# A change to a kernel

A Trainium2 kernel in raw Bass. Each change is traced through the code before it is run; then its result is given, and at the end why.

## The inputs

From the reference program:

~~~python
kernel_name = 'mk_gnn_resnorm_d4_gnn_r64_8f796e'
~~~

The reference program's inputs, by name, type and shape:

~~~text
x: float32 [100000, 32]
src: int32 [25000]
dst: int32 [25000]
edge_attr_3: float32 [25000, 3]
edge_attr_5: float32 [25000, 5]
edge_type_86: int32 [25000]
edge_weight: float32 [25000]
edge_weight1: float32 [25000, 1]
L0_gnn_W: float32 [32, 32]
L0_gnn_b: float32 [32]
L0_gnn_gamma: float32 [32]
L0_gnn_beta: float32 [32]
L1_gnn_weight: float32 [16, 32, 32]
L1_gnn_w_comp: float32 [86, 16]
L1_gnn_self_loop_weight: float32 [32, 32]
L1_gnn_A1_w: float32 [32, 32]
L1_gnn_A1_b: float32 [32]
L1_gnn_A2_w: float32 [32, 32]
L1_gnn_A2_b: float32 [32]
L1_gnn_rel_emb: float32 [86, 32]
L3_gnn_W: float32 [6, 8, 8]
~~~

## The kernel

This version passes the check below. Parts that the changes do not touch are left out, as marked.

~~~python
from contextlib import ExitStack
import concourse.bass as bass
from concourse import mybir
N, E, D = 100000, 25000, 32
BLOCKS, TILES = 4, 7
BLOCK = TILES * 32
CHUNK = BLOCKS * BLOCK
CHUNKS = -(-E // CHUNK)
PAIRS = CHUNKS // 2
PT = 2 * TILES
PAIR = 2 * CHUNK
RING = 2
ROUNDS = PAIRS // RING
# ... lines 14 to 19 left out
BASES, RELS = 16, 86
SH = 9
PLANES = 6 + SH
# ... lines 23 to 26 left out
DSTEPS = 2 * PAIRS
DSTRIDE = (N - 128 * DK) // (DSTEPS - 1)
assert (N - 128 * DK) % (DSTEPS - 1) == 0 and CHUNKS == 2 * RING * ROUNDS and LEFT * STATK == N - STATS * 128 * STATK
# ... lines 30 to 33 left out
CUR, Q1, Q2, CO, QW = 0, 32, 64, 96, 112
def at(n):
    return slice(n, n + 1) if isinstance(n, int) else bass.ds(n, 1)
def whole(t):
    return t[tuple([slice(None)] * len(t.shape))]
def build(nc, x, src, dst, attr3, attr5, etype, ew, ew1, bgb_in, w_gcn, w2, w4, wq, relc, wcat, cg, wt,
# ... lines 40 to 43 left out
    with ctx:
        def sb(name, shape, dt=fp32):
            return ctx.enter_context(nc.sbuf_tensor(name, shape, dt))
        def sem(name):
            return ctx.enter_context(nc.semaphore(name))
        Z = sb("Z", [128, PAIRS, PT, 2 * D])
        P = sb("P", [128, PAIRS, PT, D])
# ... lines 51 to 57 left out
        scal = sb("scal", [128, PLANES, PAIRS, PT])
        srcs, dsts, degree, ends, weight, home = (scal[:, k] for k in range(6))
        dinv = sb("dinv", [128, PAIRS, PT])
        dis = sb("dis", [128, PAIRS, PT])
        endinv = sb("endinv", [128, PAIRS, PT])
        minus = sb("minus", [128, PAIRS, PT])
        norm2 = sb("norm2", [128, PAIRS, PT])
        i_src = sb("i_src", [128, PAIRS, PT], i32)
        i_dst = sb("i_dst", [128, PAIRS, PT], i32)
        i_aug = sb("i_aug", [128, PAIRS, PT], i32)
        i_out = sb("i_out", [128, PAIRS, PT], i32)
        i_ptr = sb("i_ptr", [128, PAIRS, PT], i32)
        i_home = sb("i_home", [128, PAIRS, PT], i32)
        idx2 = sb("idx2", [128, RING, PT], i32)
        trow = sb("trow", [128, PAIRS, PT, 4])
# ... lines 73 to 77 left out
        left = planes[:, 3 * PLANES * BLOCK:3 * PLANES * BLOCK + 7 * PAIRS * PT].rearrange("p (k c t) -> p k c t", k=7, t=PT)
# ... lines 79 to 81 left out
        cgs = wide[0:D, 0:6 * D * SH].rearrange("p (k f n) -> p k f n", k=6, f=D)
        bs2 = wide[0:D, 6 * D * SH:7 * D * SH].rearrange("p (f n) -> p f n", n=SH)
        by_rows = wide[0:ROWS, 7 * D * SH:]
# ... lines 85 to 92 left out
        oh = wide[:, 0:PAIR].rearrange("p (h e) -> p h e", h=2)
        types = wide[:, PAIR:2 * PAIR].bitcast(i32)
        prod = wide[:, 2 * PAIR:2 * PAIR + 4 * D * BASES].rearrange("p (q k n) -> p q k n", q=2, k=2)
        wide2 = sb("wide2", [128, PAIR + PT * (QW + D)])
        stx = wide2[:, 0:2 * STATK * D].rearrange("p (q k f) -> p q k f", q=2, f=D)
        sta = wide2[:, 2 * STATK * D:2 * STATK * (D + AUG)].rearrange("p (q k f) -> p q k f", q=2, f=AUG)
        fx = wide2[:, 0:PAIR].rearrange("p (q e) -> p q e", q=2)
        pz = wide2[:, PAIR:PAIR + PT * 2 * D].rearrange("p (t f) -> p t f", f=2 * D)
        cur = wide2[:, PAIR:PAIR + 2 * PT * D].rearrange("p (q t f) -> p q t f", q=2, f=D)
        qs = wide2[:, PAIR + 2 * PT * D:PAIR + PT * (QW + D)].rearrange("p (t f) -> p t f", f=QW - D)
# ... lines 103 to 116 left out
        ob = sb("ob", [128, PT, D])
        ca = sb("ca", [128, PT, BASES])
# ... lines 119 to 132 left out
        wqs = sb("wqs", [128, QW])
        relcs = sb("relcs", [128, D + BASES])
        wcs = sb("wcs", [128, D * BASES])
        relno = sb("relno", [128, 1])
        wts = sb("wts", [32, 6, D])
        bs = sb("bs", [128, D, SH])
        bank = [ctx.enter_context(nc.psum_tensor(f"bank{i}", [128, 512], fp32)) for i in range(8)]
        G = bank[7][0:32, 0:D + 1]
# ... lines 141 to 150 left out
        staged = each("staged", "D T A R O1 O2 O3 H")
        used = each("used", "A O1 O2 O3")
        stored = each("stored", "B R O1 O2 O3")
        turned = each("turned", "B R H")
        fx_set = each("fx_set", "B R H")
        var_set = each("var_set", "B R O3 H")
        std_set = each("std_set", "B R O3 H")
        gathered = {n: [sem(f"gathered_{n}{j}") for j in range(RING)] for n in "D T A R O1 O2 O3 H".split()}
        scattered = [sem(f"scattered{j}") for j in range(RING)]
        tabled = {n: [sem(f"tabled_{n}{j}") for j in range(RING)] for n in "B R O1 O2 O3".split()}
        (copied_a, gram_set, gram_used, pz_set, bn_out, bn_used, types_in, types_read, q_set, q_out, q_used, dot_set, tanh_set,
         xb_set_r, xb_used_r, xb_set_h, xb_used_h, rows_set) = (sem(n) for n in (
             "copied_a gram_set gram_used pz_set bn_out bn_used types_in types_read q_set q_out q_used dot_set tanh_set "
             "xb_set_r xb_used_r xb_set_h xb_used_h rows_set").split())
# ... lines 165 to 173 left out
        def hold(eng, semaphore, value, passed=None):
            if isinstance(value, int):
                if value > 0:
                    eng.wait_ge(semaphore, value)
            else:
                eng.wait_ge(semaphore, value)
                if passed is not None:
                    eng.sem_inc(passed, 1)
        def last(c):
            return isinstance(c, int) and c >= PAIRS
# ... lines 184 to 187 left out
        turns = ((bank[0], bank[1]), (bank[6], bank[7]))
# ... lines 189 to 191 left out
        def _(sp):
            for t, a in ((idn, ident), (own, own_in), (bown, own_blocks), (relno, relno_in), (wg, w_gcn), (w2s, w2), (w4s, w4), (wqs, wq),
                         (relcs, relc), (wcs, wcat), (cgs, cg), (wts, wt), (bgb, bgb_in.unsqueeze(0).broadcast_to([128, 3, D]))):
# ... lines 195 to 216 left out
            def load_stat(q, n0, parts):
                rows = x[n0:n0 + parts * STATK] if isinstance(n0, int) else x[bass.ds(n0, parts * STATK)]
                sp.dma_start(stx[0:parts, q], rows.rearrange("(p k) f -> p k f", k=STATK)).then_inc(stx_in[q], 16)
            def store_stat(q, n0, parts):
                rows = aug[n0:n0 + parts * STATK] if isinstance(n0, int) else aug[bass.ds(n0, parts * STATK)]
# ... lines 222 to 236 left out
            def store_table(name, table, c, j, rows):
                hold(sp, stored[name], c + 1)
                view = table.rearrange("(c p t) f -> c p t f", p=128, t=PT)[at(c)]
                sp.dma_start(view.rearrange("c p t f -> (c p) t f"), rows).then_inc(tabled[name][j], 16)
            def dense_rows(t, k):
                n = 128 * DK
                v = t[k * DSTRIDE:k * DSTRIDE + n] if isinstance(k, int) else t[bass.ds(k * DSTRIDE, n)]
                return v.rearrange("(p k) f -> p (k f)", k=DK)
            def dense_store(k):
                hold(sp, d_set, k + 1)
                sp.dma_start(dense_rows(out, k), do_).then_inc(d_out, 16)
            def dense_load(k):
                hold(sp, d_y, k)
                sp.dma_start(dx, dense_rows(x, k)).then_inc(d_in, 16)
            def b_round(r):
                for j in range(RING):
                    c = RING * r + j
                    store_table("B", tab_b, c, j, chunk(Z, c, D))
            rounds(sp, b_round)
            def load_types(c):
                n = min(PAIR, E - c * PAIR) if isinstance(c, int) else PAIR
                row = etype[c * PAIR:c * PAIR + n] if isinstance(c, int) else etype[bass.ds(c * PAIR, n)]
                hold(sp, types_read, c)
                sp.dma_start(types[:, 0:n], row.unsqueeze(0).broadcast_to([128, n])).then_inc(types_in, 16)
            def r_round(r):
                for j in range(RING):
                    c = RING * r + j
                    if not last(c + 1):
                        load_types(c + 1)
                    store_table("R", tab_r, c, j, chunk(Z, c, D))
            load_types(0)
            rounds(sp, r_round)
            dense_load(0)
            for name, table, first in (("O1", tab_o1, 0), ("O2", tab_o2, PAIRS)):
                def o_round(r, name=name, table=table, first=first):
                    for j in range(RING):
                        store_table(name, table, RING * r + j, j, ob[:, :, :])
                        k = first + RING * r + j
                        dense_store(k)
                        if not (isinstance(k, int) and k == DSTEPS - 1):
                            dense_load(k + 1)
                rounds(sp, o_round)
            def o3_round(r):
                for j in range(RING):
                    c = RING * r + j
                    store_table("O3", tab_o3, c, j, chunk(Z, c, D))
            rounds(sp, o3_round)
            sp.wait_ge(d_out, 16 * DSTEPS)
        @block.gpsimd
        def _(pool):
            def gather(name, table, rows, c, j, width=D):
                hold(pool, staged[name], c + 1, pool_passed)
                for t in range(PT):
                    nc.gpsimd.indirect_dma_start(
                        slot[:, j, t, 0:width], None, table, bass.IndirectOffsetOnAxis(ap=idx[:, j, t:t + 1], axis=0),
                        bounds_check=rows - 1, oob_is_err=False).then_inc(gathered[name][j], 16)
                if name == "R":
                    for t in range(PT):
                        nc.gpsimd.indirect_dma_start(
                            slot[:, j, t, D:2 * D], None, table, bass.IndirectOffsetOnAxis(ap=idx2[:, j, t:t + 1], axis=0),
                            bounds_check=rows - 1, oob_is_err=False).then_inc(gathered[name][j], 16)
            def gathers(name, table, rows, width=D):
                def body(r):
                    for j in range(RING):
                        gather(name, table, rows, RING * r + j, j, width)
                rounds(pool, body)
            gathers("D", x, N)
            for q in range(2):
                pool.wait_ge(aug_out[q], 16 * ((STATS + 2 - q) // 2))
# ... lines 306 to 317 left out
            for name, prev, table in (("R", "B", tab_b), ("O1", "R", tab_r), ("O2", "O1", tab_o1), ("O3", "O2", tab_o2)):
                for q in range(2):
                    pool.wait_ge(tabled[prev][q], 16 * PAIRS // 2)
                gathers(name, table, ROWS * BLOCK)
            for q in range(2):
                pool.wait_ge(tabled["O3"][q], 16 * PAIRS // 2)
            pool.wait_ge(d_out, 16 * DSTEPS)
# ... lines 325 to 330 left out
            def h_round(r):
                for j in range(RING):
                    c = RING * r + j
                    gather("H", tab_o3, ROWS * BLOCK, c, j)
                    if not (isinstance(c, int) and c == 0):
                        scatter(c - 1, (j - 1) % RING)
            rounds(pool, h_round)
            scatter(PAIRS - 1, (PAIRS - 1) % RING)
# ... lines 339 to 341 left out
        def _(act):
# ... lines 343 to 367 left out
            def a_round(r):
                for j in range(RING):
# ... lines 370 to 372 left out
                    if not last(c + RING):
# ... lines 374 to 378 left out
            def root(name, c, n=2 * PT):
                hold(act, var_set[name], c + 1)
                nc.scalar.activation(ystd[:, 0:n], yvar[:, 0:n], ACT.Sqrt, bias=eps[:, 0:1], scale=1.0 / D).then_inc(std_set[name], 1)
            def evacuate(name, c, h, k):
                a, b = turns[h]
                hold(act, turned[name], c + 1)
                copy(fx[0:k, h, 0:512], a[0:k, :])
                copy(fx[0:k, h, 512:CHUNK], b[0:k, 0:CHUNK - 512]).then_inc(fx_set[name], 1)
            act.wait_ge(bn_set, 1)
            def fetch_b(c):
                hold(act, turned["B"], 2 * c)
                copy(pz[:, :, 0:D], chunk(Z, c, 0, D))
                copy(pz[:, :, D:], chunk(P, c, 0, D)).then_inc(pz_set, 1)
                for h in range(2):
                    hold(act, bn_out, 2 * c + h - 1)
                    evacuate("B", 2 * c + h, h, 2 * D)
            fetch_b(0)
            def b_round(r):
                for j in range(RING):
                    c = RING * r + j
                    if not last(c + 1):
                        fetch_b(c + 1)
                    root("B", c)
            rounds(act, b_round)
            act.wait_ge(stored["B"], PAIRS)
            def stage_r(c, j):
                copy(idx2[:, j, :], col(i_home, c))
                stage("R", c, j, Z, i_ptr)
            for c in range(RING):
                stage_r(c, c)
            def fetch_r(c, j):
# ... lines 410 to 417 stand in the diff
                        copy(cur[:, j, TILES * h + lo:TILES * h + hi], q[:, :, 0:D])
                        op = copy(qs[:, TILES * h + lo:TILES * h + hi], q[:, :, D:])
                    op.then_inc(q_out, 1)
                hold(act, dot_set, c + 1)
                nc.scalar.activation(att[:, 1], att[:, 0], ACT.Tanh).then_inc(tanh_set, 1)
            fetch_r(0, 0)
            def r_round(r):
                for j in range(RING):
                    c = RING * r + j
                    if not last(c + RING):
                        hold(act, turned["R"], 2 * c + 2)
                        stage_r(c + RING, j)
                    if not last(c + 1):
                        hold(act, stored["R"], c)
# ... lines 432 to 452 stand in the diff
                    stage(name, c, c, rows, i_ptr)
# ... lines 454 to 466 stand in the diff
                stage("H", c, c, Z, i_ptr)
            def fetch_h(c):
                for h in range(2):
                    hold(act, xb_set_h, TILES * (2 * c + h - 1))
                    evacuate("H", 2 * c + h, h, D)
            fetch_h(0)
            def h_round(r):
                for j in range(RING):
                    c = RING * r + j
# ... lines 476 to 484 stand in the diff
            v = nc.vector
            def settle():
                v.drain()
            v.memset(whole(bs), 0.0)
            for t, value in ((bdst, FAR), (bprev, FAR), (bnext, FAR), (bsrc, 0)):
                v.memset(t[:, :], value)
            for t, value in ((planes[:, 0:2 * PLANES * BLOCK], 0.0), (by_rows[:, 0:12 * BLOCK], 0.0), (brow, 0.0), (zer, 0.0), (ones, 1.0), (eps[:, 0:1], EPS),
                             (eps[:, 1:2], EPS * EPS), (slot, 0.0), (trow, 0.0), (sta, 0.0)):
                v.memset(whole(t), value)
            settle()
            v.memset(bprev[0:1, 0:1], -1)
            v.memset(sta[:, :, :, D:D + 1], 1.0)
            v.memset(sta[:, :, :, D + 2:D + 3], float(NOWHERE))
            settle()
            v.memset(run[:, 0:1], 0.0).then_inc(cleared, 1)
            dve.wait_ge(blocks_in, 16 * 17)
            v.tensor_tensor(bcont, bdst[:, :], bprev[:, :], ALU.is_equal)
            v.tensor_tensor(bp[:, 3], bdst[:, :], bnext[:, :], ALU.not_equal)
            v.tensor_copy(bp[:, 0], bsrc[:, :])
            v.tensor_copy(bp[:, 1], bdst[:, :])
            v.tensor_copy(bp[:, 7:10], raw3.rearrange("p (e k) -> p k e", k=3))
            v.tensor_copy(bp[:, 10:15], raw5.rearrange("p (e k) -> p k e", k=5))
            settle()
            v.tensor_tensor_scan(bsum, bcont, bp[:, 4], 0.0, ALU.mult, ALU.add)
# ... lines 509 to 522 left out
            v.tensor_copy(brow[0:1, 0, 0:ROWS], bank[6][0:1, 0:ROWS])
            v.tensor_copy(brow[0:1, 1, 0:ROWS], bank[6][0:1, 128:128 + ROWS])
            v.tensor_copy(brow[0:1, 3, 0:ROWS], bank[6][0:1, 256:256 + ROWS])
            v.tensor_copy(brow[0:1, 4, 0:ROWS], bank[6][0:1, 384:384 + ROWS])
# ... lines 527 to 532 left out
            v.tensor_copy(bcarry[:, :], bank[6][0:ROWS, 256:258])
# ... lines 534 to 539 left out
            for h in range(2):
                v.tensor_copy(scal[:, :, :, TILES * h:TILES * (h + 1)].rearrange("p k c t -> p k t c"),
                              raw.rearrange("p (k t c) -> p k t c", k=PLANES, t=TILES)[:, :, :, h:CHUNKS:2])
# ... lines 543 to 572 left out
                v.tensor_copy(idx[:, j, :], col(i_dst, c)).then_inc(staged["D"], 1)
            for c in range(RING):
                stage_d(c, c)
            def d_round(r):
                for j in range(RING):
                    c = RING * r + j
                    hold(dve, gathered["D"][j], GATHER * (r + 1))
                    v.tensor_copy(chunk(Z, c, D), slot[:, j, :, 0:D])
                    settle()
                    if not last(c + RING):
                        stage_d(c + RING, j)
            rounds(dve, d_round)
            def t_round(r):
                for j in range(RING):
                    c = RING * r + j
                    hold(dve, gathered["T"][j], GATHER * r)
                    v.tensor_copy(tslot[:, j], trow[:, at(c)].rearrange("p c t f -> p (c t) f"))
                    v.tensor_copy(idx[:, j, :], col(i_aug, c)).then_inc(staged["T"], 1)
            rounds(dve, t_round)
            for k in range(6):
                w_ = over(wts[:, k], SH)
                v.tensor_tensor(bs[0:D] if k == 0 else bs2, cgs[:, k], w_, ALU.mult)
                settle()
                if k:
                    v.tensor_tensor(bs[0:D], bs[0:D], bs2, ALU.add)
# ... lines 598 to 608 stand in the diff
                n = 2 * BLOCKS
                ends_ = through[:, c * n:(c + 1) * n] if isinstance(c, int) else through[:, bass.ds(c * n, n)]
                v.tensor_tensor_scan(run[:, 1:n + 1], ends_, blk[:, :], run[:, 0:1], ALU.mult, ALU.add)
                settle()
                for q in range(BLOCKS):
# ... lines 614 to 625 stand in the diff
            v.memset(gr, 1.0)
            settle()
            dve.wait_ge(masks_in, 16 * (2 * BLOCKS + 1))
            def a_round(r):
                for j in range(RING):
                    c = RING * r + j
                    hold(dve, gathered["A"][j], GATHER * (r + 1))
                    s = slot[:, j]
                    v.tensor_tensor(sw[:, :], col(weight, c), s[:, :, D], ALU.mult)
                    v.tensor_tensor(col(norm2, c), col(weight, c), s[:, :, D + 1], ALU.mult)
                    v.tensor_copy(col(i_ptr, c), s[:, :, D + 2])
                    v.tensor_tensor(msg2[:, :, :], chunk(Z, c, D), over(col(endinv, c)), ALU.mult)
                    settle()
                    v.tensor_tensor(msg[:, :, :], s[:, :, 0:D], over(sw[:, :]), ALU.mult)
                    settle()
                    v.tensor_tensor(msg[:, :, :], msg[:, :, :], msg2[:, :, :], ALU.add).then_inc(used["A"], 1)
                    settle()
                    sum_runs(c)
                    v.tensor_tensor(msg2[:, :, :], agg[:, :, :], over(col(dinv, c)), ALU.mult)
                    settle()
                    v.tensor_copy(chunk(P, c), msg2[:, :, :])
                    hold(dve, gram_used, c)
                    v.tensor_copy(gr[:, 0, :, 0:D], msg2[:, :, :])
                    v.tensor_copy(gr[:, 1, :, 0:D], chunk(Z, c, D))
                    v.tensor_tensor(gl[:, 0], msg2[:, :, :], over(col(ends, c)), ALU.mult)
# ... lines 651 to 657 left out
            v.tensor_scalar(st[:, 0], bank[6][:, 0:D], 1.0 / N, None, ALU.mult)
            v.tensor_tensor(vv[:, :], bank[6][0:32, 64:64 + D], wg[:, :], ALU.mult).then_inc(vv_set, 1)
            dve.wait_ge(square_done, 1)
            v.tensor_scalar(st[:, 1], bank[6][:, 128:128 + D], 1.0 / N, None, ALU.mult)
# ... lines 662 to 686 left out
            v.memset(fx[64:128], 0.0)
            settle()
            v.memset(fx[64:65], 1.0)
# ... lines 690 to 707 left out
            def b_round(r):
                for j in range(RING):
                    c = RING * r + j
                    for h in range(2):
                        hold(dve, bn_out, 2 * c + h + 1)
                        e = slice(h * PT, (h + 1) * PT)
                        v.scalar_tensor_tensor(y[:, e], bank[2 + h][:, 0:PT * D].rearrange("p (n f) -> p n f", f=D), 0.0, pairs(c)[:, e],
# ... lines 715 to 719 left out
            def basis(name, c, j, n, xb_set, xb_used):
                def view(t):
                    return prod[:, t // 2 % 2, :, 0:D * n].rearrange("p k (f n) -> p k f n", n=n)
                def times(t):
                    for t in (t, t + 1):
                        hold(dve, xb_set, PT * c + t + 1)
                        v.tensor_tensor(view(t)[:, t % 2], bank[4 + t % 2][:, 0:D * n].rearrange("p (f n) -> p f n", n=n),
                                        ca[:, t, 0:n].unsqueeze(1).broadcast_to([128, D, n]), ALU.mult).then_inc(xb_used, 1)
# ... lines 728 to 734 left out
            def one_hot(c):
                hold(dve, types_in, 16 * (c + 1))
                hold(dve, q_set, 2 * c)
                for h in range(2):
                    op = v.tensor_scalar(oh[:, h].rearrange("k (t b r) -> k b t r", b=BLOCKS, r=32),
                                         types[:, h * CHUNK:(h + 1) * CHUNK].rearrange("k (b t r) -> k b t r", b=BLOCKS, r=32),
                                         relno[:, 0:1], None, ALU.is_equal)
                op.then_inc(types_read, 1)
            def dots(c):
                hold(dve, q_out, 2 * c + 2)
                v.tensor_tensor(yq[:, 0:PT], qs[:, :, Q1 - D:Q2 - D], qs[:, :, Q2 - D:CO - D], ALU.mult)
                settle()
                v.tensor_reduce(att[:, 2], yq[:, 0:PT], AX.X, ALU.add)
                settle()
                v.tensor_scalar(att[:, 0], att[:, 2], float(D ** -0.5), 0.0, ALU.mult, ALU.max).then_inc(dot_set, 1)
            one_hot(0)
            dots(0)
            v.memset(run[:, 0:1], 0.0)
            settle()
            def r_round(r):
                for j in range(RING):
                    c = RING * r + j
                    hold(dve, tanh_set, c + 1)
                    v.tensor_tensor(ca[:, :, :], qs[:, :, CO - D:], over(att[:, 1], BASES), ALU.mult).then_inc(q_used, 1)
                    settle()
                    if not last(c + 1):
                        one_hot(c + 1)
                    basis("R", c, j, BASES, xb_set_r, xb_used_r)
                    sum_runs(c)
                    v.tensor_tensor(agg[:, :, :], agg[:, :, :], cur[:, j], ALU.add)
                    v.tensor_copy(yh[:, :, 0], chunk(Z, c, 0, D))
                    settle()
                    v.scalar_tensor_tensor(yh[:, :, 1], agg[:, :, :], 0.0, chunk(Z, c, D), ALU.max, ALU.add)
                    settle()
                    if not last(c + 1):
                        dots(c + 1)
# ... lines 771 to 812 stand in the diff
                        if name == "O1":
                            v.tensor_scalar(yq[:, 0:PT], chunk(Z, c, 0, D), 1.0 - ALPHA, 0.0, ALU.mult, ALU.max)
# ... lines 815 to 822 stand in the diff
                        if name == "O3":
                            v.tensor_scalar(msg[:, :, :], msg[:, :, :], 0.0, 1.0, ALU.max, ALU.min)
                            v.tensor_tensor(yh[:, :, 0], chunk(Z, c, 0, D), chunk(P, c), ALU.add)
                            settle()
                            v.tensor_tensor(yh[:, :, 1], chunk(Z, c, D), msg[:, :, :], ALU.add)
                            settle()
                            layer_norm(name, c, pairs(c)).then_inc(stored[name], 1)
                        else:
# ... lines 831 to 839 stand in the diff
                for j in range(RING):
                    c = RING * r + j
                    v.tensor_copy(ca[:, :, 0:SH], scal[:, 6:PLANES, at(c)].rearrange("p k c t -> p (c t) k"))
                    settle()
                    basis("H", c, j, SH, xb_set_h, xb_used_h)
                    sum_runs(c)
                    v.tensor_tensor(y[:, 0:PT], agg[:, :, :], chunk(Z, c, D), ALU.add)
                    if not (isinstance(c, int) and c < RING):
                        hold(dve, scattered[j], GATHER * r)
                    v.tensor_copy(oidx[:, j, :], col(i_out, c))
                    settle()
                    layer_norm("H", c, oslot[:, j], PT).then_inc(rows_set, 1)
                    settle()
            rounds(dve, h_round)
        @block.tensor
        def _(pe):
            t_ = nc.tensor
            pe.wait_ge(consts_in, 16 * 13)
            pe.wait_ge(cleared, 1)
            t_.matmul(G, zer[:, 0:32], zer[:, 0:D + 1], start=True, stop=False)
            pe.wait_ge(ends_scanned, 1)
            t_.transpose(bank[6][0:1, 0:ROWS], bsum[:, BLOCK - 1:BLOCK], idn[0:ROWS, 0:ROWS])
            t_.transpose(bank[6][0:1, 128:128 + ROWS], bpref[:, BLOCK - 1:BLOCK], idn[0:ROWS, 0:ROWS])
            t_.transpose(bank[6][0:1, 256:256 + ROWS], bp[:, 5, 0:1], idn[0:ROWS, 0:ROWS])
            t_.transpose(bank[6][0:1, 384:384 + ROWS], blast[:, 0:1], idn[0:ROWS, 0:ROWS]).then_inc(ends_turned, 1)
            pe.wait_ge(ends_summed, 1)
            t_.matmul(bank[6][0:ROWS, 256:257], brow[0:1, 2, 0:ROWS], ones[0:1, 0:1], start=True, stop=True)
            t_.matmul(bank[6][0:ROWS, 257:258], brow[0:1, 5, 1:ROWS + 1], ones[0:1, 0:1], start=True, stop=True).then_inc(carry_out, 1)
            def stat(k, q, parts):
                hold(pe, sta_set, k + 1)
                for i in range(STATK):
                    op = t_.matmul(G, sta[0:parts, q, i, 0:D], sta[0:parts, q, i, 0:D + 1], start=False, stop=False)
# ... lines 872 to 877 left out
            def a_round(r):
                for j in range(RING):
                    c = RING * r + j
                    hold(pe, gram_set, c + 1)
                    for q in range(2):
                        for t in range(PT):
                            end = isinstance(c, int) and c == PAIRS - 1 and q == 1 and t == PT - 1
                            op = t_.matmul(G, gl[:, q, t, :], gr[:, q, t, :], start=False, stop=end)
                    op.then_inc(gram_used, 1)
            rounds(pe, a_round)
            t_.drain().then_inc(gram_done, 1)
            pe.wait_ge(gram_read, 1)
            t_.matmul(bank[6][:, 0:D], srep[:, :], wg[:, :], start=True, stop=True)
            t_.matmul(bank[6][0:32, 64:64 + D], gram[:, 0:D], wg[:, :], start=True, stop=True).then_inc(mean_done, 1)
            pe.wait_ge(vv_set, 1)
            t_.matmul(bank[6][:, 128:128 + D], ones[0:32, :], vv[:, :], start=True, stop=True).then_inc(square_done, 1)
            def turn(name, rows, h, k):
                for t in range(TILES):
                    b = turns[h][t // 4]
                    op = t_.transpose(b[0:k, 128 * (t % 4):128 * (t % 4) + 128], rows[:, TILES * h + t, 0:k], idn[:, :])
                op.then_inc(turned[name], 1)
            pe.wait_ge(bn_set, 1)
            def b_round(r):
                for j in range(RING):
                    c = RING * r + j
                    hold(pe, pz_set, c + 1)
                    for h in range(2):
                        hold(pe, fx_set["B"], 2 * c + h - 1, pe_passed)
                        turn("B", pz, h, 2 * D)
                    for h in range(2):
                        hold(pe, fx_set["B"], 2 * c + h + 1)
                        hold(pe, bn_used, 2 * c + h - 1)
                        for t in range(TILES):
                            op = t_.matmul(bank[2 + h][:, 2 * D * t:2 * D * (t + 1)], fx[:, h, 128 * t:128 * (t + 1)], w2s[:, :],
# ... lines 912 to 950 stand in the diff
                hold(pe, d_xt, k)
                for g in range(8):
                    op = t_.transpose(bank[g // 4][:, 128 * (g % 4):128 * (g % 4 + 1)], dx[:, 128 * g:128 * (g + 1)], idn[:, :])
                op.then_inc(d_turned, 1)
                hold(pe, d_xt, k + 1)
                hold(pe, d_y, k)
                for h in range(2):
                    t_.matmul(bank[2 + h][:, :], ones[0:1, :], t16[0:1].rearrange("p n f -> p (n f)"), start=True, stop=False)
                for g in range(8):
                    op = t_.matmul(bank[2 + g // 4][:, 128 * (g % 4):128 * (g % 4 + 1)], dxt[:, 128 * g:128 * (g + 1)], w4s[:, :],
                                   start=False, stop=g % 4 == 3)
                op.then_inc(d_prod, 1)
            for first in (0, PAIRS):
                def o_round(r, first=first):
                    for j in range(RING):
                        dense(first + RING * r + j)
                rounds(pe, o_round)
            def turn_h(c, r, j, h):
                hold(pe, gathered["H"][j], GATHER * (r + 1))
                hold(pe, fx_set["H"], 2 * c + h - 1)
                turn("H", slot[:, j], h, D)
            for h in range(2):
                turn_h(0, 0, 0, h)
            def h_round(r):
                for j in range(RING):
# ... lines 976 to 983 stand in the diff
    import math
    import numpy as np
    combos = [(0, 0, 0), (0, 1, 1), (1, 0, 1), (1, 1, 0), (1, 1, 1), (2, 1, 1)]
    def coefficient(j1, m1, j2, m2, j3, m3):
        f = math.factorial
        lo, hi = max(0, j2 - j3 - m1, j1 + m2 - j3), min(j1 + j2 - j3, j1 - m1, j2 + m2)
        pref = (2 * j3 + 1) * f(j3 + j1 - j2) * f(j3 - j1 + j2) * f(j1 + j2 - j3) / f(j1 + j2 + j3 + 1)
        pref *= f(j3 + m3) * f(j3 - m3) * f(j1 - m1) * f(j1 + m1) * f(j2 - m2) * f(j2 + m2)
        return math.sqrt(pref) * sum((-1) ** v / (f(v) * f(j1 + j2 - j3 - v) * f(j1 - m1 - v) * f(j2 + m2 - v) * f(j3 - j2 + m1 + v)
                                                  * f(j3 - j1 - m2 + v)) for v in range(lo, hi + 1))
    def basis(l):
        q = np.zeros((2 * l + 1, 2 * l + 1), complex)
        for m in range(-l, 0):
            q[l + m, l - m], q[l + m, l + m] = 2 ** -0.5, -1j * 2 ** -0.5
        q[l, l] = 1
        for m in range(1, l + 1):
            q[l + m, l + m], q[l + m, l - m] = (-1) ** m * 2 ** -0.5, 1j * (-1) ** m * 2 ** -0.5
        return (-1j) ** l * q
    table = np.zeros((6, D, D, SH), np.float32)
    for n, (l1, l2, l3) in enumerate(combos):
        c = np.zeros((2 * l1 + 1, 2 * l2 + 1, 2 * l3 + 1), complex)
        for m1 in range(-l1, l1 + 1):
            for m2 in range(-l2, l2 + 1):
                if abs(m1 + m2) <= l3:
                    c[m1 + l1, m2 + l2, m1 + m2 + l3] = coefficient(l1, m1, l2, m2, l3, m1 + m2)
        c = np.einsum("ij,kl,mn,ikn->jlm", basis(l1), basis(l2), np.conj(basis(l3)).T, c).real
        c /= np.linalg.norm(c)
        for m in range(8):
            for j in range(2 * l2 + 1):
                for o in range(8):
                    for k in range(2 * l3 + 1):
                        table[n, m if l2 == 0 else 8 + 3 * m + j, o if l3 == 0 else 8 + 3 * o + k, l1 * l1:(l1 + 1) ** 2] = c[:, j, k]
    return table
def kernel(**inputs):
# ... lines 1018 to 1026 left out
    wq = np.zeros((128, QW), np.float32)
# ... lines 1028 to 1030 left out
    wq[32:64, Q2:Q2 + D] = a["L1_gnn_A2_w"].T
    wq[64, Q2:Q2 + D] = a["L1_gnn_A2_b"]
    relc, wcat = np.zeros((128, D + BASES), np.float32), np.zeros((128, D * BASES), np.float32)
    relc[0:RELS, 0:D], relc[0:RELS, D:] = a["L1_gnn_rel_emb"], a["L1_gnn_w_comp"]
    wcat[0:D] = a["L1_gnn_weight"].transpose(1, 2, 0).reshape(D, D * BASES)
# ... lines 1036 to 1038 left out
    p, c, t = np.meshgrid(np.arange(128), np.arange(PAIRS), np.arange(PT), indexing="ij")
    own = (PAIR * c + PT * p + t).astype(np.float32)
    k, t, lane = (v.reshape(-1) for v in np.meshgrid(np.arange(ROWS), np.arange(TILES), np.arange(32), indexing="ij"))
    c, partition = k // BLOCKS, 32 * (k % BLOCKS) + lane
    own_blocks = (PAIR * (c // 2) + PT * partition + TILES * (c % 2) + t).astype(np.float32).reshape(ROWS, BLOCK)
# ... lines 1044 to 1062 left out
~~~

## The check

Each version is built for the chip and then run in the instruction-level simulator with its race detector on. The run must end, and the outputs must be finite and agree with the reference within bounds. A version can fail by a data race, a semaphore race, a deadlock, NaN or inf, wrong values, a read of memory that it has not written, or a refusal by the build. The simulator fills memory that was never written with NaN and refuses most reads of bytes that still belong to an earlier tile. The race detector takes semaphore waits and drains, with what follows from them, as order. Queue order serves between TensorE's matmuls and transposes, except in the row-tile case below; on another engine it does not order a compute instruction's write after an earlier compute instruction's read, whatever the distance. It also counts as data races, when nothing orders them, two engines on one PSUM bank and 32-partition quadrant, reads included; two matmuls from different row tiles of one tiling mode into one bank and quadrant; and two Pool instructions in which different Q7 cores both read or both write the same 16 partitions, the cores being counted from each operand's start partition. A wait on an engine's compute instruction covers its earlier compute instructions. Most reads of SBUF or PSUM bytes last written under another tensor's name are refused, padding included.

## Change 1, to the kernel above

~~~diff
--- before.py
+++ after.py
@@ -410,8 +410,8 @@
                 for h in range(2):
                     hold(act, xb_set_r, TILES * (2 * c + h - 1))
                     evacuate("R", 2 * c + h, h, 2 * D)
-                hold(act, q_used, c)
-                for h in range(2):
+                    if h == 0:
+                        hold(act, q_used, c)
                     hold(act, q_set, 2 * c + h + 1)
                     for b, lo, hi in ((bank[2], 0, 4), (bank[3], 4, TILES)):
                         q = b[:, 0:(hi - lo) * QW].rearrange("p (t w) -> p t w", w=QW)
@@ -432,21 +432,26 @@
                         fetch_r(c + 1, (j + 1) % RING)
                     root("R", c)
             rounds(act, r_round)
-            def dense(k):
+            def dense_turned(k):
                 hold(act, d_turned, k + 1)
                 hold(act, d_prod, k)
                 copy(dxt[:, 0:512], bank[0][:, :])
                 copy(dxt[:, 512:1024], bank[1][:, :]).then_inc(d_xt, 1)
+            def dense_square1(k):
                 hold(act, d_c1, k + 1)
                 nc.scalar.activation(dq, dc, ACT.Square).then_inc(d_q1, 1)
+            def dense(k, more):
                 hold(act, d_v1, k + 1)
                 nc.scalar.activation(dstd[:, :], dvar[:, :], ACT.Sqrt, bias=eps[:, 1:2], scale=(1.0 + EPS) / D).then_inc(d_s1, 1)
                 hold(act, d_x2, k + 1)
                 nc.scalar.activation(dq, dy, ACT.Relu, scale=1.0 - ALPHA).then_inc(d_relu, 1)
+                if more:
+                    dense_turned(k + 1)
                 hold(act, d_c2, k + 1)
                 nc.scalar.activation(dy, dq, ACT.Square).then_inc(d_q2, 1)
                 hold(act, d_v2, k + 1)
                 nc.scalar.activation(dstd[:, :], dvar[:, :], ACT.Sqrt, bias=eps[:, 1:2], scale=(1.0 + EPS) / D).then_inc(d_s2, 1)
+            dense_turned(0)
             for name, prev, rows in (("O1", "R", Z), ("O2", "O1", P), ("O3", "O2", P)):
                 act.wait_ge(stored[prev], PAIRS)
                 for c in range(RING):
@@ -454,13 +459,16 @@
                 def o_round(r, name=name, rows=rows):
                     for j in range(RING):
                         c = RING * r + j
+                        k = (0 if name == "O1" else PAIRS) + c
+                        if name != "O3":
+                            dense_square1(k)
                         if not last(c + RING):
                             hold(act, used[name], c + 1)
                             stage(name, c + RING, j, rows, i_ptr)
                         if name == "O3":
                             root(name, c)
                         else:
-                            dense((0 if name == "O1" else PAIRS) + c)
+                            dense(k, not (isinstance(k, int) and k == DSTEPS - 1))
                 rounds(act, o_round)
             act.wait_ge(stored["O3"], PAIRS)
             for c in range(RING):
@@ -476,9 +484,9 @@
                     if not last(c + RING):
                         hold(act, turned["H"], 2 * c + 2)
                         stage("H", c + RING, j, Z, i_ptr)
+                    root("H", c, PT)
                     if not last(c + 1):
                         fetch_h(c + 1)
-                    root("H", c, PT)
             rounds(act, h_round)
         @block.vector
         def _(dve):
@@ -598,11 +606,12 @@
                     settle()
             def flat(t):
                 return t[:, :, :].rearrange("p t f -> p (t f)")
-            def sum_runs(c):
+            def sum_in_blocks(c):
                 v.transpose(fm, flat(msg))
                 settle()
                 v.tensor_tensor_scan(fs, two(cont, c), fm, 0.0, ALU.mult, ALU.add)
                 settle()
+            def sum_over_blocks(c):
                 for q in range(BLOCKS):
                     v.tensor_copy(blk[:, q::BLOCKS], fs[32 * q:32 * q + 32, BLOCK - 1::BLOCK])
                 settle()
@@ -614,12 +623,17 @@
                     v.tensor_copy(carry[32 * q:32 * q + 32, :], run[:, q:n:BLOCKS])
                 settle()
                 v.tensor_copy(run[:, 0:1], run[:, n:n + 1])
+            def sum_out(c):
                 for h in range(2):
                     e = slice(h * BLOCK, (h + 1) * BLOCK)
                     v.scalar_tensor_tensor(fo[:, e], two(pref, c)[:, e], carry[:, h:h + 1], fs[:, e], ALU.mult, ALU.add)
                 settle()
                 v.transpose(flat(agg), fo)
                 settle()
+            def sum_runs(c):
+                sum_in_blocks(c)
+                sum_over_blocks(c)
+                sum_out(c)
             def two(t, c):
                 e = t[:, 2 * c:2 * c + 2] if isinstance(c, int) else t[:, bass.ds(2 * c, 2)]
                 return e.rearrange("p c e -> p (c e)")
@@ -771,42 +785,50 @@
                     layer_norm("R", c, pairs(c)).then_inc(stored["R"], 1)
                     settle()
             rounds(dve, r_round)
-            def dense(k):
+            def groups(t):
+                return t.rearrange("p (k f) -> p k f", f=D)
+            def dense_first(k):
                 hold(dve, d_prod, k + 1)
                 v.scalar_tensor_tensor(dy[:, 0:512], bank[2][:, :], 0.0, dx[:, 0:512], ALU.max, ALU.add)
                 v.scalar_tensor_tensor(dy[:, 512:1024], bank[3][:, :], 0.0, dx[:, 512:1024], ALU.max, ALU.add).then_inc(d_y, 1)
                 settle()
-                def groups(t):
-                    return t.rearrange("p (k f) -> p k f", f=D)
                 v.tensor_reduce(dsum[:, :], groups(dy), AX.X, ALU.add)
                 settle()
                 v.scalar_tensor_tensor(groups(dc), over(dsum[:, :]), 1.0 / D, groups(dy), ALU.mult, ALU.subtract).then_inc(d_c1, 1)
+            def dense_spread1(k):
                 hold(dve, d_q1, k + 1)
                 v.tensor_reduce(dvar[:, :], groups(dq), AX.X, ALU.add).then_inc(d_v1, 1)
+            def dense_norm1(k):
                 hold(dve, d_s1, k + 1)
                 v.reciprocal(dr[:, :], dstd[:, :])
                 settle()
                 v.scalar_tensor_tensor(groups(dy), groups(dc), -1.0, over(dr[:, :]), ALU.mult, ALU.mult).then_inc(d_x2, 1)
+            def dense_second(k):
                 hold(dve, d_relu, k + 1)
                 v.scalar_tensor_tensor(dc, dq, 1.0, dy, ALU.min, ALU.add)
                 settle()
                 v.tensor_reduce(dsum[:, :], groups(dc), AX.X, ALU.add)
                 settle()
                 v.scalar_tensor_tensor(groups(dq), over(dsum[:, :]), 1.0 / D, groups(dc), ALU.mult, ALU.subtract).then_inc(d_c2, 1)
+            def dense_spread2(k):
                 hold(dve, d_q2, k + 1)
                 v.tensor_reduce(dvar[:, :], groups(dy), AX.X, ALU.add).then_inc(d_v2, 1)
+            def dense_norm2(k):
                 hold(dve, d_s2, k + 1)
                 v.reciprocal(dr[:, :], dstd[:, :])
                 settle()
                 hold(dve, d_out, 16 * k)
                 v.scalar_tensor_tensor(groups(do_), groups(dq), -1.0, over(dr[:, :]), ALU.mult, ALU.mult).then_inc(d_set, 1)
-                settle()
             for name in ("O1", "O2", "O3"):
                 v.memset(run[:, 0:1], 0.0)
                 settle()
                 def o_round(r, name=name):
                     for j in range(RING):
                         c = RING * r + j
+                        k = (0 if name == "O1" else PAIRS) + c
+                        dense = name != "O3"
+                        if dense:
+                            dense_first(k)
                         hold(dve, gathered[name][j], GATHER * (r + 1))
                         v.tensor_tensor(msg[:, :, :], slot[:, j, :, 0:D], over(col(norm2, c)), ALU.mult).then_inc(used[name], 1)
                         v.tensor_scalar(msg2[:, :, :], chunk(Z, c, D), 1.0 - ALPHA, None, ALU.mult)
@@ -815,8 +837,18 @@
                             settle()
                             v.tensor_scalar(chunk(P, c), yq[:, 0:PT], 1.0, None, ALU.min)
                         settle()
-                        sum_runs(c)
+                        if dense:
+                            dense_spread1(k)
+                        sum_in_blocks(c)
+                        if dense:
+                            dense_norm1(k)
+                        sum_over_blocks(c)
+                        if dense:
+                            dense_second(k)
+                        sum_out(c)
                         v.tensor_tensor(agg[:, :, :], agg[:, :, :], over(col(dis, c)), ALU.mult)
+                        if dense:
+                            dense_spread2(k)
                         settle()
                         v.scalar_tensor_tensor(msg[:, :, :], agg[:, :, :], ALPHA, msg2[:, :, :], ALU.mult, ALU.add)
                         settle()
@@ -831,9 +863,8 @@
                             if not (isinstance(c, int) and c == 0):
                                 hold(dve, tabled[name][(j - 1) % RING], 16 * (r + j))
                             v.tensor_scalar(ob[:, :, :], msg[:, :, :], 0.0, 1.0, ALU.max, ALU.min).then_inc(stored[name], 1)
+                            dense_norm2(k)
                         settle()
-                        if name != "O3":
-                            dense((0 if name == "O1" else PAIRS) + c)
                 rounds(dve, o_round)
             v.memset(run[:, 0:1], 0.0)
             def h_round(r):
@@ -912,39 +943,45 @@
                                            start=True, stop=True)
                         op.then_inc(bn_out, 1)
             rounds(pe, b_round)
-            def products(name, c, h, rhs, n, xb_set, xb_used):
-                for t in range(TILES * h, TILES * (h + 1)):
-                    hold(pe, xb_used, PT * c + t - 1)
-                    t_.matmul(bank[4 + t % 2][:, 0:n], fx[:, h, 128 * (t % TILES):128 * (t % TILES + 1)], rhs,
-                              start=True, stop=True).then_inc(xb_set, 1)
+            def product(c, t, rhs, n, xb_set, xb_used):
+                hold(pe, xb_used, PT * c + t - 1)
+                t_.matmul(bank[4 + t % 2][:, 0:n], fx[:, t // TILES, 128 * (t % TILES):128 * (t % TILES + 1)], rhs,
+                          start=True, stop=True).then_inc(xb_set, 1)
             def turn_r(c, r, j, h):
                 hold(pe, gathered["R"][j], 2 * GATHER * (r + 1), pe_passed)
                 hold(pe, fx_set["R"], 2 * c + h - 1, pe_passed)
                 turn("R", slot[:, j], h, 2 * D)
-            def attend(c, h):
-                hold(pe, fx_set["R"], 2 * c + h + 1)
-                hold(pe, q_out, 2 * c + h)
-                hold(pe, types_read, c + 1)
-                for t in range(TILES):
-                    b = bank[2] if t < 4 else bank[3]
-                    o = QW * (t % 4)
-                    t_.matmul(b[:, o:o + QW], fx[:, h, 128 * t:128 * (t + 1)], wqs[:, :], start=True, stop=False)
-                    op = t_.matmul(b[:, o + Q2:o + QW], oh[:, h, 128 * t:128 * (t + 1)], relcs[:, :], start=False, stop=True)
-                op.then_inc(q_set, 1)
+            def attend(c, h, t):
+                if t == 0:
+                    hold(pe, fx_set["R"], 2 * c + h + 1)
+                    hold(pe, q_out, 2 * c + h)
+                    hold(pe, types_read, c + 1)
+                b = bank[2] if t < 4 else bank[3]
+                o = QW * (t % 4)
+                t_.matmul(b[:, o:o + QW], fx[:, h, 128 * t:128 * (t + 1)], wqs[:, :], start=True, stop=False)
+                op = t_.matmul(b[:, o + Q2:o + QW], oh[:, h, 128 * t:128 * (t + 1)], relcs[:, :], start=False, stop=True)
+                if t == TILES - 1:
+                    op.then_inc(q_set, 1)
             for h in range(2):
                 turn_r(0, 0, 0, h)
             for h in range(2):
-                attend(0, h)
+                for t in range(TILES):
+                    attend(0, h, t)
             def r_round(r):
                 for j in range(RING):
                     c = RING * r + j
-                    for h in range(2):
-                        products("R", c, h, wcs[:, :], D * BASES, xb_set_r, xb_used_r)
-                        if not last(c + 1):
-                            turn_r(c + 1, r + (j + 1) // RING, (j + 1) % RING, h)
+                    for t in range(TILES):
+                        product(c, t, wcs[:, :], D * BASES, xb_set_r, xb_used_r)
                     if not last(c + 1):
                         for h in range(2):
-                            attend(c + 1, h)
+                            turn_r(c + 1, r + (j + 1) // RING, (j + 1) % RING, h)
+                    for t in range(TILES):
+                        product(c, TILES + t, wcs[:, :], D * BASES, xb_set_r, xb_used_r)
+                        if not last(c + 1):
+                            attend(c + 1, 0, t)
+                    if not last(c + 1):
+                        for t in range(TILES):
+                            attend(c + 1, 1, t)
             rounds(pe, r_round)
             def dense(k):
                 hold(pe, d_in, 16 * (k + 1))
@@ -976,8 +1013,10 @@
                     c = RING * r + j
                     for h in range(2):
                         hold(pe, fx_set["H"], 2 * c + h + 1)
-                        products("H", c, h, bs[:, :, :].rearrange("p f n -> p (f n)"), D * SH, xb_set_h, xb_used_h)
-                        if not last(c + 1):
+                        for t in range(TILES * h, TILES * (h + 1)):
+                            product(c, t, bs[:, :, :].rearrange("p f n -> p (f n)"), D * SH, xb_set_h, xb_used_h)
+                    if not last(c + 1):
+                        for h in range(2):
                             turn_h(c + 1, r + (j + 1) // RING, (j + 1) % RING, h)
             rounds(pe, h_round)
 def coupling():
~~~

### Trace

1. The diff, hunk by hunk:
   - ACT `fetch_r`: the evacuation of `fx[:, h]` and the copy out of banks 2/3 share one loop over h. `q_used` is held only at h == 0.
   - ACT dense: split into `dense_turned` (banks 0/1 to `dxt`, `d_turned`, `d_prod`, `d_xt`), `dense_square1` (`d_c1`, `d_q1`) and `dense(k, more)`. `dense_turned(0)` stands before the O phases, and `dense_turned(k + 1)` inside `dense(k)`.
   - ACT `o_round`: `dense_square1(k)` comes first, then stage, then `dense(k, ...)`.
   - ACT `h_round`: `root` moves ahead of `fetch_h(c + 1)`.
   - DVE `sum_runs`: split in three.
   - DVE dense: split in six pieces and interleaved with the parts of `sum_runs` in `o_round`. The last `settle` is shared.
   - PE R phase: `product` and `attend` go per tile. Both `turn_r` calls follow the first seven products.
   - PE H phase: both halves of the products, then both `turn_h` calls.

2. Constants: BLOCK = 224, CHUNK = 896, CHUNKS = 28, PAIRS = 14, PT = 14, DSTEPS = 28, ROUNDS = 7.

3. R phase on ACT and PE: can the merged loop hang? Start: PE runs `turn_r(0, 0, 0, h)`, whose `fx_set` targets are -1 and 0, so `turned["R"]` reaches 2. ACT evacuates half 0 (`fx_set` 1), then holds `q_set` >= 1. PE `attend(0, 0, 0)` holds `fx_set` >= 1, `q_out` >= 0 and `types_read` >= 1; tile 6 raises `q_set` to 1. ACT copies, `q_out` = 1, and evacuates half 1 (`fx_set` 2). `attend(0, 1, 0)` holds `fx_set` >= 2 and `q_out` >= 1. Both halves finish.

4. R phase, c = 0. PE products 0 to 6 bring `xb_set_r` to 7. `turn_r(1, ...)` holds `fx_set` >= 1 and 2, both met. ACT `fetch_r(1)` holds `xb_set_r` >= 7, evacuates half 0, and holds `q_used` >= 1, which DVE raises after `tanh_set` >= 1 and before `basis`. Product 7 needs `xb_used` >= 6 from `basis`. `attend(1, 0, 0)` needs `fx_set` >= 3, `q_out` >= 2 and `types_read` >= 2; `one_hot(1)` precedes `basis(0)` and only needs `q_set` >= 2. After product 13 `xb_set_r` is 14, so ACT evacuates half 1 and `attend(1, 1, 0)` proceeds on `fx_set` >= 4 and `q_out` >= 3. A middle trip c = 6 shifts these by 14c, 2c or c alike. At c = 13 `last(c + 1)` drops turn and attend on PE and the fetch on ACT. No cycle.

5. R phase memory: does evacuation overwrite an `fx` half still being read? `fx[:, 0]` for c + 1 waits for 14c + 7 products. The attends of pair c on that half were issued earlier on PE, and the Trainium skill's PSUM page says MATMULs start and complete in program order, so the wait covers them. `fx[:, 1]` waits for 14c + 14. Banks 2/3 are rewritten only after `q_out`, banks 0/1 and 6/7 only after `fx_set`. `attend` keeps its start=True and start=False pair adjacent, and `product` between pairs writes banks 4/5, so no accumulation bits are lost. `qs` is guarded by `q_used`, and `cur[:, j]` by `hold(act, stored["R"], c)`. These close.

6. `dense_turned(0)` now precedes `act.wait_ge(stored["R"], PAIRS)`. Can `dxt` be written while R still runs? It holds `d_turned` >= 1. PE's `dense(0)` holds `d_in` >= 16, and SP issues `dense_load(0)` only after `rounds(sp, r_round)`, whose last `store_table` held `stored["R"]` >= 14. The order is carried through.

7. O1, c = 0, k = 0, engine by engine.
   - SP has issued `dense_load(0)`: `d_in` = 16.
   - PE `dense(0)`: transposes, `d_turned` = 1; then `hold(pe, d_xt, 1)`.
   - ACT `dense_turned(0)`: `d_xt` = 1. PE multiplies into banks 2/3, `d_prod` = 1.
   - ACT stages O1 for c = 0 and 1, so the gathers run.
   - DVE `dense_first(0)`: `d_y` = 1, `d_c1` = 1.
   - ACT `dense_square1(0)`: `d_q1` = 1. DVE gets `gathered["O1"]`, raises `used` to 1, runs `dense_spread1(0)`, `d_v1` = 1. ACT stages c = 2.
   - ACT `dense(0, True)`: `d_s1` = 1. DVE `dense_norm1(0)`: `d_x2` = 1. ACT Relu: `d_relu` = 1.

8. Next on ACT is `if more: dense_turned(k + 1)`, so `dense_turned(1)` opens with `hold(act, d_turned, k + 1)`, that is `d_turned` >= 2. Who raises it to 2? Only PE `dense(1)`, at `op.then_inc(d_turned, 1)`, after `hold(pe, d_in, 16 * (k + 1))`, that is `d_in` >= 32.

9. Who raises `d_in` to 32? SP's `dense_load(1)`. The SP stream is untouched by the diff: `store_table(name, table, RING * r + j, j, ob[:, :, :])`, then `dense_store(k)`, then `dense_load(k + 1)`. The store opens with `hold(sp, stored["O1"], 1)` and `dense_store(0)` with `hold(sp, d_set, k + 1)`, that is `d_set` >= 1. SP cannot reach the load of step 1 before both are met. Was a load two steps ahead issued before the loop? The only call there is `dense_load(0)`, so no.

10. Who raises `d_set` to 1? DVE `dense_norm2(0)`, after `hold(dve, d_s2, 1)`. `d_s2` comes from the second Sqrt in ACT's `dense(0, True)`, which stands after `dense_turned(1)` in the same stream. DVE stops earlier still: `dense_second(0)` raises `d_c2` to 1, `sum_out` runs, and `dense_spread2(0)` holds `d_q2` >= 1, whose Square is also behind `dense_turned(1)` on ACT. `stored["O1"]` comes later on DVE again.

11. Could a wait in that ring be skipped? `hold` leaves out a wait only for an integer target of 0 or less; here the targets are 2, 32, 1 and 1. `more` is false only at k = DSTEPS - 1 = 27. A register-held k always waits. The ring is ACT (`d_turned` 2) on PE (`d_in` 32) on SP (`stored["O1"]`, then `d_set`) on DVE (`d_q2` 1) on ACT. It does not depend on timing. The old order did `dense_turned(k + 1)` after `d_s2` of step k, which left SP free.

12. Remaining places. H phase: `root("H", c, PT)` waits for `var_set`, which needs the products of c from `fx` already set by `fetch_h(c)`, so no ring. `turn_h(c + 1, h)` holds `fx_set` >= 2c + 1 and 2c + 2, both met. The DVE pieces of `sum_runs` keep their settles. Aliasing of the dense buffers is in lines left out; it does not bear on step 11.

13. The early phases and the R phase show no fault in the printed lines. In the first trip of O1, four engines wait on each other on every schedule, so the forecast is a run that never ends.

Verdict before the run: it deadlocks (chance of passing: 3 in 100).

### Result

The version deadlocked.

~~~text
DeadlockException: Deadlock detected!
simulate(): machine quiescent with 6 timeline(s) still parked — deadlock:
  Core 0: DVE waits for ACT, ACT waits for PE, PE waits for SP, SP waits for DVE.
  The program has branches, so an instruction said to be still to come may never run.
  Core 0: DVE is stuck at I-5750 (TensorReduce, kernel.py:815): dense_q2 (Sem222) is 0 and must be >= 1. ACT I-3689 (Activation, kernel.py:451) would add 1, but comes 3 instructions after I-3685, where ACT is stuck; 11 more instructions would add to it.
  Core 0: ACT is stuck at I-3685 (EventSemaphore, just before kernel.py:344): dense_turned (Sem211) is 1 and must be >= 2. PE I-8870 (Matmult, kernel.py:990) would add 1, but comes 8 instructions after I-8862, where PE is stuck; 10 more instructions would add to it.
  Core 0: PE is stuck at I-8862 (EventSemaphore, just before kernel.py:990): dense_in (Sem210) is 16 and must be >= 32. SP I-280 (DMACopy, kernel.py:250) would add 16, but comes 2 instructions after I-276, where SP is stuck; 10 more instructions would add to it.
  Core 0: SP is stuck at I-276 (DMACopy, kernel.py:240): stored_O1 (Sem145) is 0 and must be >= 1. DVE I-5754 (TensorScalarPtr, kernel.py:865) would add 1, but comes 4 instructions after I-5750, where DVE is stuck; 5 more instructions would add to it.
  Core 0: PL is stuck at I-1975 (EventSemaphore, just before kernel.py:290): staged_O1 (Sem135) is 3 and must be >= 4. ACT I-3696 (Activation, kernel.py:344) would add 1, but comes 7 instructions after I-3685, where ACT is stuck; 2 more instructions would add to it.
~~~

## Trying a fix

Steps 8 to 11 found this ring: ACT at dense_turned (1 of 2), PE at dense_in (16 of 32), SP at stored_O1, DVE at dense_q2. A repair must put `dense_turned(k + 1)` behind the Sqrt raising `d_s2`, since SP's load also needs `d_set`.

~~~diff
--- before.py
+++ after.py
@@ -446,10 +446,10 @@
                 hold(act, d_x2, k + 1)
                 nc.scalar.activation(dq, dy, ACT.Relu, scale=1.0 - ALPHA).then_inc(d_relu, 1)
-                if more:
-                    dense_turned(k + 1)
                 hold(act, d_c2, k + 1)
                 nc.scalar.activation(dy, dq, ACT.Square).then_inc(d_q2, 1)
                 hold(act, d_v2, k + 1)
                 nc.scalar.activation(dstd[:, :], dvar[:, :], ACT.Sqrt, bias=eps[:, 1:2], scale=(1.0 + EPS) / D).then_inc(d_s2, 1)
+                if more:
+                    dense_turned(k + 1)
             dense_turned(0)
             for name, prev, rows in (("O1", "R", Z), ("O2", "O1", P), ("O3", "O2", P)):
~~~

With `d_q2` and `d_s2` raised first, DVE reaches `stored` and `d_set`, SP loads step k + 1, and PE transposes it before ACT needs it. The next trip's `dense_first` still gets its product, also from step 13 to 14. The counts are unchanged. The remaining risk is that a dense buffer, likely declared in left-out lines, shares bytes with `msg`, `yq` or `fs`, now live between the dense pieces; the deadlock would have hidden that. Chance of passing: 83 in 100.

The patched version passed the check.

The run confirms that the deadlock is gone and that the O and H phases finish; the patched version was not run on a chip. The patch cures the fault and gives up the overlap of copying step k + 1 into `dxt` before the second Square. The "must" in the try is too strong: SP's `dense_load(k + 1)`, which holds only `d_y`, could instead go ahead of both stores. The forecast's shared bytes were a guess at left-out lines.

## Why change 1 failed

The deciding rule comes from the code and the message: an engine stops at its unmet wait, so later increments in its stream never come. Before the change, the copy for step k + 1 came after `d_s2` of step k, so store and load could proceed first. A chip would hang too, since the Trainium skill's page on debugging hangs lists unsatisfiable semaphore waits as a cause.

The trace in hindsight. The forecast of a run that never ends was right, and steps 8 to 10 decided it. Step 4 is false in a detail: it says `one_hot(1)` only needs `q_set` >= 2, but it first holds `types_in` >= 32. SP's `load_types(1)`, whose wait on `types_read` >= 1 is met by `one_hot(0)`, supplies that, so no hang follows. The failing run reached O1, so the R phase order of steps 3 and 4 does not hang. The H phase of step 12 was reached only by the patched version, which passed. Step 12 left the dense buffers' aliasing to unprinted lines; the verdict did not rest on it, and the passing run reported no fault there.

To carry over. When a change moves an engine's wait for step k + 1 ahead of its own work for step k, follow who feeds that wait through every engine, including the untouched DMA queue, and check that nothing which feeds it, such as the load for k + 1, stands behind a wait that needs the work now placed after the moved wait.
